# A change to a kernel

A Trainium2 kernel in raw Bass. Each change is traced through the code before it is run; then its result is given, and at the end why.

## The inputs

From the reference program:

~~~python
kernel_name = 'mk_gnn_ffn_d1_gnn_r8_f9ee32'
~~~

The reference program's inputs, by name, type and shape:

~~~text
x: float32 [6250, 256]
src: int32 [200000]
dst: int32 [200000]
edge_type_16: int32 [200000]
L0_gnn_relvectors: float32 [16, 256]
L0_gnn_w_ih: float32 [768, 256]
L0_gnn_w_hh: float32 [768, 256]
L0_gnn_b_ih: float32 [768]
L0_gnn_b_hh: float32 [768]
L0_ffn_Wg: float32 [256, 8]
L0_ffn_bg: float32 [8]
L0_ffn_W1: float32 [8, 256, 512]
L0_ffn_b1: float32 [8, 512]
L0_ffn_W2: float32 [8, 512, 256]
L0_ffn_b2: float32 [8, 256]
~~~

## The kernel

This version passes the check below. Parts that the changes do not touch are left out, as marked.

~~~python
from contextlib import ExitStack
import numpy as np
import concourse.bass as bass
from concourse import mybir
F32 = mybir.dt.float32
BF16 = mybir.dt.bfloat16
F16 = mybir.dt.float16
F32R = mybir.dt.float32r
I32 = mybir.dt.int32
I16 = mybir.dt.int16
U32 = mybir.dt.uint32
ALU = mybir.AluOpType
ACT = mybir.ActivationFunctionType
AX = mybir.AxisListType.X
ds = bass.ds
N, D, E, R = 6250, 256, 200000, 16
NE, H = 8, 512
KT = D // 128
HS = H // 128
EPS = 1e-5
CH = 128
GC = 4
GE = GC * CH
WIN = 64
STEP_G = 2
SC = STEP_G * GC
STEPS = -(-E // (STEP_G * GE))
GROUPS = STEPS * STEP_G
RT = -(-GROUPS // 128)
PARTS = 3
PD = PARTS * D
RING_S = 2
RING_G = RING_S * STEP_G
IDXR = 8
LEAD = 4
R3 = 3 * R
# ... lines 37 to 46 stand in the diff
LN_J = 8
PAIRS = NE * H // 256
LN_CH = LN_ROWS // LN_J
LN_REST = N - 128 * LN_ROWS
XB = 4
W1_CUTS = 4
HB = 3
BIG = 1.0e6
LIVE = 9 * T
OVER = LIVE
ZEROS = LIVE + WIN
ACOLS = LIVE + 2 * WIN
BANDS = 5
BT = TILES // BANDS
BW = -(-BT * T // WIN)
# ... lines 62 to 74 stand in the diff
    part = (np.arange(128)[:, None] // R == np.arange(PARTS)[None, :])
    cols = np.concatenate([limit, low, part], axis=1).astype(np.float32)
    t = np.arange(TILES)
    at = T * ((TILES - 1 - t) % (LIVE // T))
    band_at = T * (BT - 1 - t % BT)
    where = np.concatenate([at, np.where(at == 0, OVER, ZEROS), band_at, np.full(TILES, ZEROS)]).astype(np.int32)[None, :]
    return ident, ramp, np.ascontiguousarray(cols), where
def gnn_ffn_kernel(nc, x, src, dst, etype, rel, w_ih, w_hh, b_ih, b_hh, Wg, bg, W1, b1, W2, b2,
# ... lines 83 to 86 left out
    with ExitStack() as ctx:
        def sb(name, shape, dt=F32):
            return ctx.enter_context(nc.sbuf_tensor(name, shape, dt))
        def sem(name):
            return ctx.enter_context(nc.semaphore(name))
        ident = sb("ident", [128, 128])
        ident16 = sb("ident16", [128, 128], BF16)
        ramp = sb("ramp", [128, WIN + R3])
        cols = sb("cols", [128, 2 * RT + PARTS])
        limit, low, is_part = cols[:, 0:RT], cols[:, RT:2 * RT], cols[:, 2 * RT:2 * RT + PARTS]
        where = sb("where", [1, 4 * TILES], I32)
        ones = sb("ones", [128, 128])
        with nc.sbuf_tensor("stage", [128, 2 * NE * KT * H], F32) as stage:
# ... lines 100 to 105 left out
        rels = sb("rels", [R3, D], BF16)
        wg = sb("wg", [128, KT, NE])
        wgh = sb("wgh", [128, KT, NE], F32R)
        wgl = sb("wgl", [128, KT, NE], F32R)
# ... lines 110 to 112 left out
        bias = sb("bias", [128, 44])
        half_rz = sb("half_rz", [128, 4])
        b1c = bias[:, 0:32].rearrange("p (e s) -> p e s", e=NE)
        bihc = bias[:, 32:38]
        bhhc = bias[:, 38:44]
        src_t = sb("src_t", [128, GROUPS * GC], I16)
        dst_t = sb("dst_t", [128, GROUPS * GC], I16)
        typ_t = sb("typ_t", [128, GROUPS * GC], I16)
        base_i = sb("base_i", [1, GROUPS], I32)
        gmax = sb("gmax", [128, RT])
        gmin = sb("gmin", [128, RT])
        base = sb("base", [128, RT])
        viol = sb("viol", [128, 3, RT])
        vsum = sb("vsum", [128, 1])
        ok = sb("ok", [128, 1])
        flag = sb("flag", [1, 1], I32)
        acc = sb("acc", [128, KT, ACOLS])
# ... lines 130 to 163 left out
        nat = stage[:, o:o + 3 * RT * GE].rearrange("p (s r e) -> p s r e", s=3, r=RT)
        nat_i = nat.bitcast(I32)
        o += 3 * RT * GE
        tmin = stage[:, o:o + GE]
# ... lines 168 to 177 left out
        diag = gflat[:, 0:RT * 128]
        base_bc = gflat[:, RT * 128:2 * RT * 128]
        rel_rest = gflat[0:R3, 2 * RT * 128:2 * RT * 128 + D]
        rel_sum = gflat[0:R3, 2 * RT * 128 + D:2 * RT * 128 + 2 * D]
        turn = gflat[0:1, 3 * RT * 128:3 * RT * 128 + GROUPS]
        raw_rel = y[0:R3, 0, :]
        P = [ctx.enter_context(nc.psum_tensor(f"P{b}", [128, 512], F32)) for b in range(8)]
# ... lines 185 to 191 stand in the diff
        s_xc = [sem(f"s_xc{c}") for c in range(XB)]
        s_hst = [sem(f"s_hst{c}") for c in range(HB)]
        s_ln_var = sem("s_ln_var")
        s_ln_std = sem("s_ln_std")
# ... lines 196 to 201 left out
        s_natf = sem("s_natf")
        s_viol = sem("s_viol")
        s_violb = sem("s_violb")
        s_diag = sem("s_diag")
        s_baseb = sem("s_baseb")
        s_based = sem("s_based")
        s_tr = sem("s_tr")
        s_dst_out = sem("s_dst_out")
        s_tr_out = sem("s_tr_out")
        w1_high = sem("w1_high")
        w1_low = sem("w1_low")
        s_raw1 = sem("s_raw1")
# ... lines 214 to 219 stand in the diff
        counts_done = sem("counts_done")
        cts_ready = sem("cts_ready")
        agg_done = sem("agg_done")
        acc_added = sem("acc_added")
# ... lines 224 to 266 left out
        y_moved = sem("y_moved")
        dve_chain = sem("dve_chain")
        def table_whole(eng):
            for r in range(HB):
                eng.wait_ge(s_hst[r], 16 * len(range(r, LN_CH + 1, HB)))
        def chunk_rows(c):
            return (128, LN_J) if c < LN_CH else (LN_REST, 1)
        def paths(eng, fast, general):
            eng.wait_ge(s_flag, 1)
            bad = eng.value_load(flag[0:1, 0:1], min_val=0, max_val=2 * RT * 128)
# ... lines 277 to 280 left out
            eng.end_ifs()
        def no_steps(f, k):
            return None
# ... lines 284 to 296 stand in the diff
                sum_band(b)
                with eng.Fori(0, BT) as j:
                    t = b * BT + j
                    gru(t, no_steps)
                    tile(t, no_steps, False)
        block = ctx.enter_context(nc.Block())
        @block.sync
        def _(sp):
            def load_chunk(c):
                if c < LN_CH:
                    sp.dma_start(xc[:, c % XB, :, :], x_rows[:, c * LN_J:(c + 1) * LN_J, :]).then_inc(s_xc[c % XB], 16)
# ... lines 308 to 313 stand in the diff
            whole = E // GE - rows * 128
# ... lines 315 to 330 stand in the diff
                    sp.wait_ge(s_rest1, c + 1)
                    load_chunk(c + XB)
                sp.wait_ge(s_part3, c + 1)
                if c < LN_CH:
# ... lines 335 to 343 left out
            sp.wait_ge(w1_low, W1_CUTS)
            sp.dma_start(w2[:, :, :, :], W2.rearrange("e (s p) d -> p e s d", p=128)).then_inc(s_experts, 16)
            with sp.Fori(0, TILES - 1) as i:
# ... lines 347 to 351 left out
                sp.dma_start(node_rows(out, i), y[:, :, :]).then_inc(y_moved, 16)
            sp.wait_ge(moe_added, TILES * NE)
            sp.dma_start(node_rows(out, TILES - 1), y[:, :, :]).then_inc(y_moved, 16)
            sp.wait_ge(y_moved, 16 * (3 + TILES))
        @block.gpsimd
        def _(pool):
# ... lines 358 to 369 stand in the diff
            def gather(r, slot, g):
                for j in range(GC):
                    nc.gpsimd.indirect_dma_start(
                        out=ring[:, r, j, :], out_offset=None, in_=h_dram,
                        in_offset=bass.IndirectOffsetOnAxis(ap=idx[:, slot, g * GC + j:g * GC + j + 1], axis=0),
                    ).then_inc(gathered[r], 16)
            def fast():
# ... lines 377 to 383 left out
                with pool.Fori(0, (STEPS - 2 * RING_S) // SLOTS) as q:
                    for k in range(SLOTS):
                        pool.wait_ge(idx_ready, q * SLOTS + (2 * RING_S + k + 1))
                        for g in range(STEP_G):
                            n = (2 * RING_S + k) * STEP_G + g
                            pool.wait_ge(agg_done, q * (SLOTS * STEP_G) + (n - RING_G + 1))
# ... lines 390 to 400 left out
        def _(act):
# ... lines 402 to 406 left out
            for part in range(PARTS):
                act.dma_start(y[part * R:(part + 1) * R, 0, :], rel).then_inc(y_moved, 16)
            act.dma_start(wg[:, :, :], Wg.rearrange("(k p) e -> p k e", p=128)).then_inc(s_weights, 16)
            for j in range(2):
                act.dma_start(bgb[:, j * NE:(j + 1) * NE], bg.rearrange("(a e) -> a e", a=1).to_broadcast([128, NE])).then_inc(s_weights, 16)
            act.dma_start(b2s[:, :], b2).then_inc(s_weights, 16)
            outs = []
            def part2(c):
                np_, nj = chunk_rows(c)
                act.wait_ge(s_rest1, c + 1)
                nc.scalar.activation(hc[c % HB][0:np_, 0:nj, D:2 * D], res[0:np_, c % 2, 0:nj, :], ACT.Copy).then_inc(s_part2, 1)
            def out_table(q):
                n, r = divmod(q, RT)
                g = min(128, GROUPS - r * 128)
                act.wait_ge(s_tr, q + 1)
                o = (dst_t, src_t, typ_t)[n][:, r * 128 * GC:(r * 128 + g) * GC].rearrange("p (g j) -> p g j", j=GC)
                nc.scalar.activation(o, P[2 + q % 4][:, :].rearrange("p (j g) -> p g j", j=GC)[:, 0:g, :], ACT.Copy).then_inc(s_tr_out, 1)
            def out_weights(q):
                act.wait_ge(s_tr, 3 * RT + q + 1)
# ... lines 426 to 435 stand in the diff
                                               bias=nmr[0:np_, c % 2, j:j + 1], scale=rstd[0:np_, c % 2, j:j + 1])
                ins.then_inc(s_ln_h, 1)
                act.wait_ge(s_ln_h, c + 1)
# ... lines 439 to 450 stand in the diff
                if c in (4, 5):
                    for q in range(3):
                        out_weights((c - 4) * 3 + q)
            part2(LN_CH)
            def step(a, k):
                if not (isinstance(a, int) and a == STEPS - 1):
                    act.wait_ge(counts_done, a + 2)
                    nc.scalar.activation(cts[:, :], P[0][0:R3, 256:256 + STEP_G * WIN], ACT.Copy).then_inc(cts_ready, 1)
            b5 = P[5][:, 0:KT * T]
            def copy_hT(t):
                act.wait_ge(h_trans, t + 1)
                nc.scalar.activation(hT[:, :, :].rearrange("p k t -> p (k t)"), b5, ACT.Copy).then_inc(hT_ready, 1)
# ... lines 463 to 467 left out
            def gate_r(t):
                act.wait_ge(r_done, t + 1)
                for m in range(KT):
                    ins = nc.scalar.activation(rT[:, m, :], b5[:, m * T:(m + 1) * T], ACT.Tanh,
                                               bias=half_rz[:, m:m + 1], scale=0.5)
                ins.then_inc(r_ready, 1)
            def gate_z(t):
                act.wait_ge(z_done, t + 1)
                for m in range(KT):
                    ins = nc.scalar.activation(zT[:, m, :], b5[:, m * T:(m + 1) * T], ACT.Tanh,
                                               bias=half_rz[:, 2 + m:3 + m], scale=0.5)
# ... lines 479 to 487 left out
            def high_x2(t):
                act.wait_ge(x2_trans, t + 1)
                nc.scalar.activation(x2h[:, :, :].rearrange("p k t -> p (k t)"), b5, ACT.Copy).then_inc(x2h_ready, 1)
            def gru(t, run):
# ... lines 492 to 495 left out
                run(step, 0)
                gate_n(t)
                run(step, 1)
                root(t)
                high_x2(t)
            def split_w1(c):
                if c == 0:
# ... lines 503 to 509 stand in the diff
                    for s in range(HS):
                        p = e * (HS // 2) + s // 2
                        if s % 2 == 0:
                            act.wait_ge(l1_done, i * PAIRS + (p + 1))
                        ins = nc.scalar.activation(gT[:, e % 2, s, :], P[2 + p % 3][:, (s % 2) * T:(s % 2 + 1) * T], ACT.Gelu,
                                                   bias=b1c[:, e, s:s + 1])
                        if s % 2:
                            ins.then_inc(gelu_done, 1)
                gelu(0)
                act.wait_ge(mask_trans, i + 1)
                nc.scalar.activation(maskT[:, :], P[5][0:NE, 64:64 + T], ACT.Copy).then_inc(maskT_ready, 1)
                gelu(1)
                run(step, 0)
                for e in range(1, NE):
                    if e + 1 < NE:
                        gelu(e + 1)
                    if more and e == 1:
                        copy_hT(i + 1)
                    if more and e == 2:
                        bias_hn(i + 1)
                    if more and e == 4:
                        gate_r(i + 1)
                    if more and e == 5:
                        gate_n(i + 1)
                    if more and e == 6:
                        root(i + 1)
# ... lines 536 to 548 stand in the diff
                    with act.Fori(0, STEPS * BW) as v:
                        act.wait_ge(g_counts, b * (STEPS * BW) + v + 1)
                        nc.scalar.activation(cts[:, :], P[0][0:R3, 256:256 + STEP_G * WIN], ACT.Copy).then_inc(g_cts, 1)
# ... lines 552 to 554 left out
        def _(dve):
            count = [0]
            at = [0]
            LINKS = 12
            def link(ins, alone=False):
                count[0] += 1
                ins.then_inc(dve_chain, 1)
                dve.wait_ge(dve_chain, at[0] * LINKS + count[0])
                if alone:
                    dve.nop(nofuse=True)
            nc.vector.memset(zero[:, :], 0.0)
            nc.vector.memset(nat[:, 1:3, RT - 1, :], 0.0)
            nc.vector.memset(nat_i[:, 0, RT - 1, :], -1).then_inc(s_pads, 1)
            def statistics(c):
                np_, nj = chunk_rows(c)
                b = c % 2
                dve.wait_ge(s_xc[c % XB], 16 * (c // XB + 1))
                for j in range(nj):
                    ins = nc.vector.bn_stats(st[0:np_, j, :], xc[0:np_, c % XB, j, :])
                link(ins)
                for j in range(nj):
                    ins = nc.vector.bn_aggr(mv[0:np_, b, j, :], st[0:np_, j, :])
                link(ins)
                nc.vector.tensor_scalar_add(var[0:np_, b, 0:nj], mv[0:np_, b, 0:nj, 1], EPS).then_inc(s_ln_var, 1)
            def coefficients(c):
                np_, nj = chunk_rows(c)
                b = c % 2
                dve.wait_ge(s_ln_std, c + 1)
                if c >= 2:
                    dve.wait_ge(s_ln_h, c - 1)
                link(nc.vector.reciprocal(rstd[0:np_, b, 0:nj], std[0:np_, b, 0:nj]))
                nc.vector.scalar_tensor_tensor(nmr[0:np_, b, 0:nj], mv[0:np_, b, 0:nj, 0], -1.0, rstd[0:np_, b, 0:nj],
                                               ALU.mult, ALU.mult).then_inc(s_ln_coef, 1)
                dve.wait_ge(s_ln_coef, c + 1)
            def part3(c):
                np_, nj = chunk_rows(c)
# ... lines 591 to 665 stand in the diff
            nc.vector.memset(ok[:, :], 0.0).then_inc(s_flag, 1)
            def lay_indices(a, slot):
                col = (a * (-SC) + (STEPS - 1) * SC) if not isinstance(a, int) else (STEPS - 1 - a) * SC
                nc.vector.tensor_copy(idx[:, slot, :], src_t[:, ds(col, SC)]).then_inc(idx_ready, 1)
            def build(a, k):
                col = (a * (-SC) + (STEPS - 1) * SC) if not isinstance(a, int) else (STEPS - 1 - a) * SC
                nc.vector.tensor_tensor(onehot[:, k % 2, :, :],
                                        dst_t[:, ds(col, SC)].unsqueeze(2).to_broadcast([128, SC, WIN]),
                                        ramp[:, 0:WIN].unsqueeze(1).to_broadcast([128, SC, WIN]), ALU.is_equal)
                nc.vector.tensor_tensor(onetype[:, k % 2, :, :],
                                        typ_t[:, ds(col, SC)].unsqueeze(2).to_broadcast([128, SC, R3]),
                                        ramp[:, WIN:WIN + R3].unsqueeze(1).to_broadcast([128, SC, R3]), ALU.is_equal).then_inc(onehots, 1)
            def step(a, k):
                last = isinstance(a, int) and a == STEPS - 1
                if not last:
                    if not (isinstance(a, int) and a == 0):
                        dve.wait_ge(agg_done, a * STEP_G)
                    build(a + 1, k + 1)
                if not isinstance(a, int) or a + LEAD < STEPS:
                    lay_indices(a + LEAD, (k + LEAD) % IDXR)
                g0 = (a * (-STEP_G) + (STEPS - 1) * STEP_G) if not isinstance(a, int) else (STEPS - 1 - a) * STEP_G
                starts = [dve.value_load(base_i[0:1, ds(g0 + g, 1)], min_val=0, max_val=LIVE - 1) for g in range(STEP_G)]
                for g in range(STEP_G):
                    dve.wait_ge(agg_done, a * STEP_G + (g + 1))
                    if g or not (isinstance(a, int) and a == 0):
                        dve.wait_ge(acc_added, a * STEP_G + g)
                    w = acc[:, :, ds(starts[g], WIN)]
                    got = P[g][:, 0:KT * WIN].rearrange("p (k n) -> p k n", k=KT)
                    nc.vector.tensor_tensor(w, got, w, ALU.add).then_inc(acc_added, 1)
            banded = [0]
            def take_sums(t):
# ... lines 697 to 700 left out
                nc.vector.tensor_tensor(red[:, :, 0:WIN], acc[:, :, ds(at_over, WIN)], red[:, :, 0:WIN], ALU.add).then_inc(red_ready, 1)
# ... lines 702 to 711 left out
            def add_rhn(t):
                dve.wait_ge(r_ready, t + 1)
                dve.wait_ge(hn_ready, t + 1)
                nc.vector.scalar_tensor_tensor(oT[:, :, :], rT[:, :, :], 1.0, oT[:, :, :], ALU.add, ALU.mult).then_inc(rhn_ready, 1)
            def add_in(t):
# ... lines 717 to 719 left out
                nc.vector.scalar_tensor_tensor(flat_o, flat_o, 0.5, P[5][:, 0:KT * T], ALU.mult, ALU.add).then_inc(pre_n, 1)
            def blend(t):
# ... lines 722 to 725 left out
                nc.vector.scalar_tensor_tensor(oT[:, :, :], oT[:, :, :], 0.5, rT[:, :, :], ALU.mult, ALU.add).then_inc(gru_ready, 1)
            def residual(t):
# ... lines 728 to 730 left out
                nc.vector.tensor_tensor(x1f, P[5][0:SUB, :], x1f, ALU.add).then_inc(x1_ready, 1)
# ... lines 732 to 739 left out
            def second_norm(t):
                dve.wait_ge(std_ready, t + 1)
                link(nc.vector.reciprocal(rstd[0:SUB, 0, 0:2], std[0:SUB, 0, 0:2]))
                for j in range(2):
                    ins = nc.vector.tensor_scalar(x2n[:, j, :], x1[:, j, :], mv[0:SUB, 0, j, 0:1], rstd[0:SUB, 0, j:j + 1],
                                                  ALU.subtract, ALU.mult)
                ins.then_inc(x2n_ready, 1)
            def low_x2(t):
                dve.wait_ge(x2h_ready, t + 1)
                nc.vector.tensor_tensor(x2l[:, :, :].rearrange("p k t -> p (k t)"), P[5][:, 0:KT * T],
# ... lines 750 to 756 stand in the diff
                add_rhn(t)
                run(step, 0)
                add_in(t)
                blend(t)
                run(step, 1)
                residual(t)
# ... lines 763 to 769 stand in the diff
                link(nc.vector.tensor_tensor(scores[:, :, :].rearrange("p j e -> p (j e)"), P[5][0:SUB, 0:2 * NE],
                                             bgb[0:SUB, :], ALU.add), alone=True)
                for j in range(2):
# ... lines 773 to 796 left out
                dve.wait_ge(y_moved, i * 16 + 16 * 3)
                nc.vector.tensor_tensor(y[:, :, :].rearrange("p j d -> p (j d)"), P[5][0:SUB, :],
                                        x1[:, :, :].rearrange("p j d -> p (j d)"), ALU.add).then_inc(y_ready, 1)
                dve.wait_ge(y_ready, i + 1)
                add_expert(0)
                for e in range(1, NE):
                    if more and e == 5:
                        add_in(i + 1)
                    if more and e == 6:
# ... lines 806 to 812 stand in the diff
                    if more and e == 5:
                        blend(i + 1)
                    if more and e == 6:
                        second_norm(i + 1)
                    if more and e == 7:
# ... lines 818 to 820 left out
                assert not more or count[0] == links_before[0] + LINKS, count[0] - links_before[0]
            links_before = [0]
            def fast():
# ... lines 824 to 832 stand in the diff
                def sum_band(b):
                    first_s = b * STEPS
                    with dve.Fori(0, STEPS // RING_S) as q:
# ... lines 836 to 838 left out
                        with dve.Fori(0, RING_S) as r:
                            s = q * RING_S + r
                            nc.vector.tensor_tensor(onetype[:, 0, :, :],
                                                    typ_t[:, ds(s * SC, SC)].unsqueeze(2).to_broadcast([128, SC, R3]),
                                                    ramp[:, WIN:WIN + R3].unsqueeze(1).to_broadcast([128, SC, R3]), ALU.is_equal).then_inc(g_type, 1)
                            with dve.Fori(0, BW) as w:
# ... lines 845 to 847 left out
                                nc.vector.tensor_tensor(onehot[:, 0, :, :],
                                                        dst_t[:, ds(s * SC, SC)].unsqueeze(2).to_broadcast([128, SC, WIN]),
                                                        ramp_w[:, :].unsqueeze(1).to_broadcast([128, SC, WIN]), ALU.is_equal).then_inc(g_onehot, 1)
                                dve.wait_ge(g_onehot, v + 1)
                                nc.vector.tensor_scalar_add(ramp_w[:, :], ramp_w[:, :], float(WIN)).then_inc(g_ramp, 1)
                                dve.wait_ge(g_agg, v + 1)
                                win = acc[:, :, ds(w * WIN, WIN)]
                                for g in range(STEP_G):
                                    if g:
                                        dve.wait_ge(g_half, v + 1)
                                    got = P[g][:, 0:KT * WIN].rearrange("p (k n) -> p k n", k=KT)
                                    nc.vector.tensor_tensor(win, got, win, ALU.add).then_inc((g_half, g_added)[g], 1)
                                dve.wait_ge(g_added, v + 1)
                            dve.wait_ge(g_ramp, (first_s + s) * (BW + 1) + b + (BW + 1))
                            nc.vector.tensor_scalar_add(ramp_w[:, :], ramp_w[:, :], -float(BW * WIN)).then_inc(g_ramp, 1)
# ... lines 863 to 869 stand in the diff
            pe.wait_ge(s_ones, 1)
            pe.wait_ge(s_viol, 1)
            nc.tensor.matmul(P[0][:, 0:1], ones[:, :], vsum[:, :], start=True, stop=True).then_inc(s_violb, 1)
            pe.wait_ge(s_diag, 1)
            nc.tensor.matmul(P[1][:, :], ones[:, :], diag, start=True, stop=True).then_inc(s_baseb, 1)
            q = 0
            def bank_free(q):
                if q >= 4:
                    pe.wait_ge(s_dst_out if q < 4 + RT else s_tr_out, q - 3 if q < 4 + RT else q - 3 - RT)
            for n in range(3):
                if n:
                    pe.wait_ge(s_natf, n)
                for r in range(RT):
# ... lines 883 to 885 left out
                    ins.then_inc(s_tr, 1)
                    q += 1
            pe.wait_ge(s_wnat, 16 * 5)
            for n in range(2):
                for m in range(3):
                    bank_free(q)
                    for k in range(KT):
                        for b in range(2):
                            at = k * 256 + b * 128
                            ins = nc.tensor.transpose(P[2 + q % 4][:, at:at + 128], wnat[:, n, 2 * m + b, k * 128:(k + 1) * 128], ident[:, :])
                    ins.then_inc(s_tr, 1)
                    q += 1
            nc.tensor.transpose(P[6][:, 0:44], bias_rows[:, :], ident[0:44, 0:44]).then_inc(s_bias, 1)
            pe.wait_ge(s_tr_out, q - RT)
            pe.wait_ge(s_weights, 16 * 4)
            def products(r, k, g):
                for f in range(KT):
                    to = P[g][:, f * WIN:(f + 1) * WIN]
                    for part in range(PARTS):
                        at = part * D + f * 128
# ... lines 906 to 935 left out
            def step(a, k):
                sums(a, k)
                next_counts(a, k)
            def transpose_h(t, before=None):
# ... lines 940 to 942 left out
                for k in range(KT):
                    for j in range(2):
                        at = k * T + j * SUB
# ... lines 946 to 972 left out
            def transpose_gru(t):
                pe.wait_ge(gru_ready, t + 1)
                for j in range(2):
                    for k in range(KT):
                        at = j * D + k * 128
                        ins = nc.tensor.transpose(P[5][0:SUB, at:at + 128], oT[:, k, j * SUB:(j + 1) * SUB], ident[:, :])
                ins.then_inc(gru_trans, 1)
            def transpose_x2(t):
                pe.wait_ge(x2n_ready, t + 1)
                for k in range(KT):
                    for j in range(2):
                        at = k * T + j * SUB
                        ins = nc.tensor.transpose(P[5][:, at:at + SUB], x2n[:, j, k * 128:(k + 1) * 128], ident[0:SUB, 0:SUB])
                ins.then_inc(x2_trans, 1)
            def gru(t, run):
# ... lines 988 to 991 left out
                run(step, 0)
                gate_in(t)
                run(step, 1)
                transpose_gru(t)
# ... lines 996 to 1002 stand in the diff
                    for n, (a, b, k) in enumerate(ops):
                        ins = nc.tensor.matmul(P[5][0:SUB, j * NE:(j + 1) * NE], a[:, k, j * SUB:(j + 1) * SUB],
                                               b[:, k, :], start=(n == 0), stop=(n == len(ops) - 1))
# ... lines 1006 to 1043 left out
                for e in range(1, NE):
# ... lines 1045 to 1052 left out
                    run(sums, e)
                    if more and e == 1:
                        transpose_h(i + 1, lambda: pe.wait_ge(y_ready, i + 1))
                    if more and e == 2:
                        gate_hn(i + 1)
                    if more and e == 7:
# ... lines 1059 to 1071 stand in the diff
                        for r in range(RING_S):
                            for g in range(STEP_G):
                                pe.wait_ge(gathered[r * STEP_G + g], n * (16 * GC) + 16 * GC)
                            s = n * RING_S + r
# ... lines 1076 to 1104 left out
~~~

## The check

Each version is built for the chip and then run in the instruction-level simulator with its race detector on. The run must end, and the outputs must be finite and agree with the reference within bounds. A version can fail by a data race, a semaphore race, a deadlock, NaN or inf, wrong values, a read of memory that it has not written, or a refusal by the build. The simulator fills memory that was never written with NaN and refuses most reads of bytes that still belong to an earlier tile. The race detector takes semaphore waits and drains, with what follows from them, as order. Queue order serves between TensorE's matmuls and transposes, except in the row-tile case below; on another engine it does not order a compute instruction's write after an earlier compute instruction's read, whatever the distance. It also counts as data races, when nothing orders them, two engines on one PSUM bank and 32-partition quadrant, reads included; two matmuls from different row tiles of one tiling mode into one bank and quadrant; and two Pool instructions in which different Q7 cores both read or both write the same 16 partitions, the cores being counted from each operand's start partition. A wait on an engine's compute instruction covers its earlier compute instructions. Most reads of SBUF or PSUM bytes last written under another tensor's name are refused, padding included.

## Change 1, to the kernel above

~~~diff
--- before.py
+++ after.py
@@ -37,10 +37,10 @@
 SUB = 125
 T = 2 * SUB
 TILES = N // T
-FIRST = 8
+FIRST = 6
 SLOTS = 8
 READ_AT = 4
-FIRST_READ = 6
+FIRST_READ = 5
 LOOPED = (STEPS - FIRST) // SLOTS
 LAST_SLOTS = (STEPS - FIRST) % SLOTS
 LN_ROWS = N // 128
@@ -62,13 +62,13 @@
 assert N % T == 0 and LN_ROWS % LN_J == 0 and FIRST % 2 == 0 and SLOTS % IDXR == 0
 assert (STEPS - RING_S * 2) % SLOTS == 0 and STEPS % RING_S == 0 and SLOTS % (2 * RING_S) == 0
 assert TILES == BANDS * BT and BW * WIN <= OVER
-assert LOOPED == TILES - 2 and LAST_SLOTS == READ_AT
+assert LOOPED == TILES - 2 and READ_AT <= LAST_SLOTS
 def shape_constants():
     ident = np.eye(128, dtype=np.float32)
     ramp = np.tile(np.concatenate([np.arange(WIN), np.arange(R3) % R]).astype(np.float32), (128, 1))
     g = np.arange(RT * 128)
     a = STEPS - 1 - np.minimum(g // STEP_G, STEPS - 1)
-    reads = np.array([FIRST_READ] + [FIRST + SLOTS * i + READ_AT for i in range(TILES - 1)])
+    reads = np.array([FIRST_READ] + [FIRST + SLOTS * i + READ_AT for i in range(TILES - 2)] + [STEPS])
     begun = (reads[None, :] <= a[:, None]).sum(1)
     limit = (N - T * begun).reshape(RT, 128).T
     low = np.maximum(limit - LIVE, 0)
@@ -185,7 +185,7 @@
         s_const = sem("s_const")
         s_ones = sem("s_ones")
         s_pads = sem("s_pads")
-        s_nat = sem("s_nat")
+        s_nat = [sem(f"s_nat{n}") for n in range(3)]
         s_wnat = sem("s_wnat")
         s_weights = sem("s_weights")
         s_experts = sem("s_experts")
@@ -214,6 +214,7 @@
         s_flag = sem("s_flag")
         s_bias = sem("s_bias")
         s_zero = sem("s_zero")
+        s_small = sem("s_small")
         gathered = [sem(f"gathered{r}") for r in range(RING_G)]
         idx_ready = sem("idx_ready")
         onehots = sem("onehots")
@@ -284,13 +285,14 @@
         def tile_loop(eng, step, first_tile, tile, between=None):
             for a in range(FIRST_READ):
                 step(a, a)
-                if between and 1 <= a <= W1_CUTS:
-                    between(a - 1)
-            first_tile(0, lambda f, k: f(FIRST_READ + k, FIRST_READ + k))
+                if between and a < W1_CUTS:
+                    between(a)
+            first_tile(0, lambda f, k: f(FIRST_READ + k, FIRST_READ + k) if FIRST_READ + k < FIRST else None)
             with eng.Fori(0, LOOPED) as i:
                 tile(i, lambda f, k: f(i * SLOTS + (FIRST + k), FIRST + k), True)
             i = LOOPED
-            tile(i, lambda f, k: f(i * SLOTS + FIRST + k, FIRST + k) if k < LAST_SLOTS else None, True)
+            tile(i, lambda f, k: f(i * SLOTS + FIRST + k, FIRST + k) if k < READ_AT else None, True,
+                 range(READ_AT, LAST_SLOTS))
             tile(i + 1, no_steps, False)
         def by_bands(eng, sum_band, gru, tile):
             with eng.Fori(0, BANDS) as b:
@@ -308,6 +310,7 @@
                 else:
                     sp.dma_start(xc[0:LN_REST, c % XB, 0, :], x[128 * LN_ROWS:N, :]).then_inc(s_xc[c % XB], 16)
             load_chunk(0)
+            load_chunk(1)
             for to, a in ((ident, c_ident), (ramp, c_ramp), (cols, c_cols), (where, c_where)):
                 sp.dma_start(to[:, :], a).then_inc(s_const, 16)
             rows = RT - 1
@@ -315,16 +318,17 @@
             left = E - (rows * 128 + whole) * GE
             for n, a in enumerate((dst, src, etype)):
                 sp.dma_start(nat_i[:, n, 0:rows, :],
-                             a[0:rows * 128 * GE].rearrange("(r p e) -> p r e", p=128, e=GE)).then_inc(s_nat, 16)
+                             a[0:rows * 128 * GE].rearrange("(r p e) -> p r e", p=128, e=GE)).then_inc(s_nat[n], 16)
                 if n == 0:
                     sp.wait_ge(s_pads, 1)
                 at = rows * 128 * GE
                 sp.dma_start(nat_i[0:whole, n, rows, :],
-                             a[at:at + whole * GE].rearrange("(p e) -> p e", e=GE)).then_inc(s_nat, 16)
+                             a[at:at + whole * GE].rearrange("(p e) -> p e", e=GE)).then_inc(s_nat[n], 16)
                 at += whole * GE
                 sp.dma_start(nat_i[whole:whole + 1, n, rows, 0:left],
-                             a[at:at + left].rearrange("(p e) -> p e", p=1)).then_inc(s_nat, 16)
-                load_chunk(n + 1)
+                             a[at:at + left].rearrange("(p e) -> p e", p=1)).then_inc(s_nat[n], 16)
+                if n < 2:
+                    load_chunk(n + 2)
             for c in range(LN_CH + 1):
                 np_, nj = chunk_rows(c)
                 if c + XB <= LN_CH:
@@ -358,12 +362,12 @@
             nc.gpsimd.memset(ones[:, :], 1.0).then_inc(s_ones, 1)
             for c in range(LN_CH + 1):
                 np_, nj = chunk_rows(c)
+                if c == LN_CH:
+                    pool.wait_ge(s_tr, 3 * RT + 6)
+                    nc.gpsimd.memset(acc[:, :, :], 0.0).then_inc(s_zero, 1)
                 pool.wait_ge(s_part1, c + 1)
                 if c >= 2:
                     pool.wait_ge(s_part3, c - 1)
-                if c == LN_CH:
-                    pool.wait_ge(s_tr, 3 * RT + 6)
-                    nc.gpsimd.memset(acc[:, :, :], 0.0).then_inc(s_zero, 1)
                 nc.gpsimd.tensor_tensor(res[0:np_, c % 2, 0:nj, :], xc[0:np_, c % XB, 0:nj, :],
                                         hc[c % HB][0:np_, 0:nj, 0:D], ALU.subtract).then_inc(s_rest1, 1)
             table_whole(pool)
@@ -426,10 +430,15 @@
                 w, m = (wihT, whhT)[q // 3], q % 3
                 nc.scalar.activation(w[:, :, m * 256:(m + 1) * 256],
                                      P[2 + (3 * RT + q) % 4][:, :].rearrange("p (k m) -> p k m", k=KT), ACT.Copy).then_inc(s_tr_out, 1)
-            for c in range(LN_CH + 1):
+            def roots(c):
                 np_, nj = chunk_rows(c)
                 act.wait_ge(s_ln_var, c + 1)
                 nc.scalar.activation(std[0:np_, c % 2, 0:nj], var[0:np_, c % 2, 0:nj], ACT.Sqrt).then_inc(s_ln_std, 1)
+            roots(0)
+            for c in range(LN_CH + 1):
+                np_, nj = chunk_rows(c)
+                if c < LN_CH:
+                    roots(c + 1)
                 act.wait_ge(s_ln_coef, c + 1)
                 for j in range(nj):
                     ins = nc.scalar.activation(xc[0:np_, c % XB, j, :], xc[0:np_, c % XB, j, :], ACT.Identity,
@@ -439,12 +448,11 @@
                 if c >= HB:
                     act.wait_ge(s_hst[c % HB], 16 * (c // HB))
                 nc.scalar.activation(hc[c % HB][0:np_, 0:nj, 0:D], xc[0:np_, c % XB, 0:nj, :], ACT.Copy).then_inc(s_part1, 1)
-                if c == 1:
-                    act.wait_ge(s_nat, 16 * 9)
-                    for n in (1, 2):
-                        nc.scalar.activation(nat[:, n, :, :], nat_i[:, n, :, :], ACT.Copy).then_inc(s_natf, 1)
                 if c:
                     part2(c - 1)
+                if c in (1, 2):
+                    act.wait_ge(s_nat[c], 16 * 3)
+                    nc.scalar.activation(nat[:, c, :, :], nat_i[:, c, :, :], ACT.Copy).then_inc(s_natf, 1)
                 if c in (3, 4):
                     for r in range(RT):
                         out_table((c - 2) * RT + r)
@@ -503,7 +511,7 @@
                     act.wait_ge(s_raw1, 16)
                 e = c * NE // W1_CUTS
                 nc.scalar.activation(w1h[:, e:e + NE // W1_CUTS, :, :], raw1[:, e:e + NE // W1_CUTS, :, :], ACT.Copy).then_inc(w1_high, 1)
-            def tile(i, run, more):
+            def tile(i, run, more, extra=()):
                 def gelu(e):
                     if e >= 2:
                         act.wait_ge(l2_done, i * NE + (e - 1))
@@ -536,13 +544,18 @@
                     if more and e == 7:
                         high_x2(i + 1)
                     run(step, e)
+                    if e == READ_AT - 1:
+                        for k in extra:
+                            step(i * SLOTS + FIRST + k, FIRST + k)
                     if more and e == 4:
                         gate_z(i + 1)
             def fast():
+                act.wait_ge(s_small, 1)
                 act.wait_ge(counts_done, 1)
                 nc.scalar.activation(cts[:, :], P[0][0:R3, 256:256 + STEP_G * WIN], ACT.Copy).then_inc(cts_ready, 1)
                 tile_loop(act, step, gru, tile, split_w1)
             def general():
+                act.wait_ge(s_small, 1)
                 for c in range(W1_CUTS):
                     split_w1(c)
                 def sum_band(b):
@@ -591,75 +604,78 @@
                 dve.wait_ge(s_part2, c + 1)
                 nc.vector.tensor_tensor(hc[c % HB][0:np_, 0:nj, 2 * D:PD], res[0:np_, c % 2, 0:nj, :],
                                         hc[c % HB][0:np_, 0:nj, D:2 * D], ALU.subtract).then_inc(s_part3, 1)
+            def edge_windows():
+                dve.wait_ge(s_nat[0], 16 * 3)
+                link(nc.vector.tensor_copy(nat[:, 0, :, :], nat_i[:, 0, :, :]))
+                nc.vector.tensor_reduce(gmax[:, :], nat[:, 0, :, :], AX, ALU.max)
+                link(nc.vector.tensor_scalar(tmin[:, :], nat[:, 0, RT - 1, :], 0.0, BIG, ALU.is_lt, ALU.mult))
+                link(nc.vector.tensor_tensor(tmin[:, :], tmin[:, :], nat[:, 0, RT - 1, :], ALU.add))
+                nc.vector.tensor_reduce(gmin[:, RT - 1:RT], tmin[:, :], AX, ALU.min)
+                nc.vector.tensor_reduce(gmin[:, 0:RT - 1], nat[:, 0, 0:RT - 1, :], AX, ALU.min)
+                link(nc.vector.tensor_scalar(base[:, :], gmax[:, :], -float(WIN - 1), 0.0, ALU.add, ALU.max))
+                dve.wait_ge(s_const, 16 * 4)
+                nc.vector.tensor_tensor(viol[:, 0, :], gmin[:, :], base[:, :], ALU.is_lt)
+                nc.vector.tensor_tensor(viol[:, 1, :], gmax[:, :], limit, ALU.is_ge)
+                link(nc.vector.tensor_scalar(viol[:, 2, :], gmax[:, :], 0.0, None, ALU.is_ge))
+                link(nc.vector.tensor_tensor(low, low, viol[:, 2, :], ALU.mult))
+                link(nc.vector.tensor_tensor(viol[:, 2, :], base[:, :], low, ALU.is_lt))
+                nc.vector.tensor_reduce(vsum[:, :], viol[:, :, :].rearrange("p a b -> p (a b)"), AX, ALU.add).then_inc(s_viol, 1)
+            def bases():
+                dve.wait_ge(s_violb, 1)
+                link(nc.vector.tensor_scalar(ok[:, :], P[0][:, 0:1], 0.5, None, ALU.is_lt))
+                link(nc.vector.tensor_scalar(base[:, :], base[:, :], ok[:, 0:1], None, ALU.mult))
+                for r in range(RT):
+                    ins = nc.vector.tensor_scalar(diag[:, r * 128:(r + 1) * 128], ident[:, :], base[:, r:r + 1], None, ALU.mult)
+                ins.then_inc(s_diag, 1)
+            def places():
+                dve.wait_ge(s_baseb, 1)
+                groups = P[1][0:1, 0:GROUPS]
+                link(nc.vector.tensor_scalar(turn, groups, float(LIVE), -float(LIVE), ALU.is_ge, ALU.mult))
+                link(nc.vector.tensor_tensor(turn, turn, groups, ALU.add))
+                link(nc.vector.tensor_copy(base_i[:, :], turn))
+                link(nc.vector.tensor_scalar(turn, turn, float(LIVE), -float(LIVE), ALU.is_ge, ALU.mult))
+                link(nc.vector.tensor_tensor(base_i[:, :], turn, base_i[:, :], ALU.add))
+                link(nc.vector.tensor_copy(base_bc[:, :], P[1][:, :]))
+            def targets():
+                for r in range(RT):
+                    g = min(128, GROUPS - r * 128)
+                    dve.wait_ge(s_tr, r + 1)
+                    nc.vector.tensor_tensor(dst_t[:, r * 128 * GC:(r * 128 + g) * GC].rearrange("p (g j) -> p g j", j=GC),
+                                            P[2 + r % 4][:, :].rearrange("p (j g) -> p g j", j=GC)[:, 0:g, :],
+                                            base_bc[:, r * 128:r * 128 + g].unsqueeze(2).to_broadcast([128, g, GC]),
+                                            ALU.subtract).then_inc(s_dst_out, 1)
+                link(nc.vector.tensor_copy(flag[:, :], P[0][0:1, 0:1]))
+            def small_weights():
+                dve.wait_ge(y_moved, 16 * 3)
+                link(nc.vector.tensor_copy(rels[:, :], raw_rel))
+                link(nc.vector.tensor_tensor(rel_rest, raw_rel, rels[:, :], ALU.subtract))
+                link(nc.vector.tensor_scalar(rel_sum, rels[:, :], is_part[0:R3, 0:1], None, ALU.mult))
+                for part in (1, 2):
+                    link(nc.vector.tensor_copy(rels[:, :], rel_rest))
+                    link(nc.vector.tensor_tensor(rel_rest, rel_rest, rels[:, :], ALU.subtract))
+                    link(nc.vector.scalar_tensor_tensor(rel_sum, rels[:, :], is_part[0:R3, part:part + 1], rel_sum, ALU.mult, ALU.add))
+                link(nc.vector.tensor_copy(rels[:, :], rel_sum))
+                nc.vector.tensor_copy(ident16[:, :], ident[:, :])
+                dve.wait_ge(s_weights, 16 * 4)
+                link(nc.vector.tensor_copy(wgh[:, :, :], wg[:, :, :]))
+                link(nc.vector.tensor_tensor(wgl[:, :, :], wg[:, :, :], wgh[:, :, :], ALU.subtract))
+                dve.wait_ge(s_bias, 1)
+                link(nc.vector.tensor_copy(bias[:, :], P[6][:, 0:44]))
+                link(nc.vector.tensor_tensor(half_rz[:, :], bihc[:, 0:4], bhhc[:, 0:4], ALU.add))
+                nc.vector.tensor_scalar(half_rz[:, :], half_rz[:, :], 0.5, None, ALU.mult).then_inc(s_small, 1)
             statistics(0)
             statistics(1)
             coefficients(0)
-            dve.wait_ge(s_nat, 16 * 9)
-            link(nc.vector.tensor_copy(nat[:, 0, :, :], nat_i[:, 0, :, :]))
-            nc.vector.tensor_reduce(gmax[:, :], nat[:, 0, :, :], AX, ALU.max)
-            link(nc.vector.tensor_scalar(tmin[:, :], nat[:, 0, RT - 1, :], 0.0, BIG, ALU.is_lt, ALU.mult))
-            link(nc.vector.tensor_tensor(tmin[:, :], tmin[:, :], nat[:, 0, RT - 1, :], ALU.add))
-            nc.vector.tensor_reduce(gmin[:, RT - 1:RT], tmin[:, :], AX, ALU.min)
-            nc.vector.tensor_reduce(gmin[:, 0:RT - 1], nat[:, 0, 0:RT - 1, :], AX, ALU.min)
-            link(nc.vector.tensor_scalar(base[:, :], gmax[:, :], -float(WIN - 1), 0.0, ALU.add, ALU.max))
-            dve.wait_ge(s_const, 16 * 4)
-            nc.vector.tensor_tensor(viol[:, 0, :], gmin[:, :], base[:, :], ALU.is_lt)
-            nc.vector.tensor_tensor(viol[:, 1, :], gmax[:, :], limit, ALU.is_ge)
-            link(nc.vector.tensor_scalar(viol[:, 2, :], gmax[:, :], 0.0, None, ALU.is_ge))
-            link(nc.vector.tensor_tensor(low, low, viol[:, 2, :], ALU.mult))
-            link(nc.vector.tensor_tensor(viol[:, 2, :], base[:, :], low, ALU.is_lt))
-            nc.vector.tensor_reduce(vsum[:, :], viol[:, :, :].rearrange("p a b -> p (a b)"), AX, ALU.add).then_inc(s_viol, 1)
-            coefficients(1)
-            statistics(2)
-            dve.wait_ge(s_violb, 1)
-            link(nc.vector.tensor_scalar(ok[:, :], P[0][:, 0:1], 0.5, None, ALU.is_lt))
-            link(nc.vector.tensor_scalar(base[:, :], base[:, :], ok[:, 0:1], None, ALU.mult))
-            for r in range(RT):
-                ins = nc.vector.tensor_scalar(diag[:, r * 128:(r + 1) * 128], ident[:, :], base[:, r:r + 1], None, ALU.mult)
-            ins.then_inc(s_diag, 1)
-            part3(0)
-            coefficients(2)
-            statistics(3)
-            dve.wait_ge(s_baseb, 1)
-            groups = P[1][0:1, 0:GROUPS]
-            link(nc.vector.tensor_scalar(turn, groups, float(LIVE), -float(LIVE), ALU.is_ge, ALU.mult))
-            link(nc.vector.tensor_tensor(turn, turn, groups, ALU.add))
-            link(nc.vector.tensor_copy(base_i[:, :], turn))
-            link(nc.vector.tensor_scalar(turn, turn, float(LIVE), -float(LIVE), ALU.is_ge, ALU.mult))
-            link(nc.vector.tensor_tensor(base_i[:, :], turn, base_i[:, :], ALU.add))
-            link(nc.vector.tensor_copy(base_bc[:, :], P[1][:, :]))
-            for r in range(RT):
-                g = min(128, GROUPS - r * 128)
-                dve.wait_ge(s_tr, r + 1)
-                nc.vector.tensor_tensor(dst_t[:, r * 128 * GC:(r * 128 + g) * GC].rearrange("p (g j) -> p g j", j=GC),
-                                        P[2 + r % 4][:, :].rearrange("p (j g) -> p g j", j=GC)[:, 0:g, :],
-                                        base_bc[:, r * 128:r * 128 + g].unsqueeze(2).to_broadcast([128, g, GC]),
-                                        ALU.subtract).then_inc(s_dst_out, 1)
-            part3(1)
-            coefficients(3)
-            link(nc.vector.tensor_copy(flag[:, :], P[0][0:1, 0:1]))
-            dve.wait_ge(y_moved, 16 * 3)
-            link(nc.vector.tensor_copy(rels[:, :], raw_rel))
-            link(nc.vector.tensor_tensor(rel_rest, raw_rel, rels[:, :], ALU.subtract))
-            link(nc.vector.tensor_scalar(rel_sum, rels[:, :], is_part[0:R3, 0:1], None, ALU.mult))
-            for part in (1, 2):
-                link(nc.vector.tensor_copy(rels[:, :], rel_rest))
-                link(nc.vector.tensor_tensor(rel_rest, rel_rest, rels[:, :], ALU.subtract))
-                link(nc.vector.scalar_tensor_tensor(rel_sum, rels[:, :], is_part[0:R3, part:part + 1], rel_sum, ALU.mult, ALU.add))
-            link(nc.vector.tensor_copy(rels[:, :], rel_sum))
-            link(nc.vector.tensor_copy(ident16[:, :], ident[:, :]))
-            dve.wait_ge(s_weights, 16 * 4)
-            link(nc.vector.tensor_copy(wgh[:, :, :], wg[:, :, :]))
-            link(nc.vector.tensor_tensor(wgl[:, :, :], wg[:, :, :], wgh[:, :, :], ALU.subtract))
-            for c in range(4, LN_CH + 1):
-                statistics(c)
-                part3(c - 2)
-                coefficients(c)
-            part3(LN_CH - 1)
-            dve.wait_ge(s_bias, 1)
-            link(nc.vector.tensor_copy(bias[:, :], P[6][:, 0:44]))
-            link(nc.vector.tensor_tensor(half_rz[:, :], bihc[:, 0:4], bhhc[:, 0:4], ALU.add))
-            link(nc.vector.tensor_scalar(half_rz[:, :], half_rz[:, :], 0.5, None, ALU.mult))
+            between = {0: edge_windows, 1: bases, 2: places, 3: targets}
+            for c in range(LN_CH + 1):
+                if c + 2 <= LN_CH:
+                    statistics(c + 2)
+                if c + 1 <= LN_CH:
+                    coefficients(c + 1)
+                if c in between:
+                    between[c]()
+                if c:
+                    part3(c - 1)
             part3(LN_CH)
             dve.wait_ge(s_zero, 1)
             dve.wait_ge(s_tr_out, 2 * RT)
@@ -750,7 +766,7 @@
                                         x2h[:, :, :].rearrange("p k t -> p (k t)"), ALU.subtract).then_inc(x2l_ready, 1)
             def gru(t, run):
                 if banded[0]:
-                    at[0], count[0] = t, links_prep
+                    at[0], count[0] = t, links_prep[0]
                 if run is not no_steps:
                     dve.wait_ge(acc_added, FIRST_READ * STEP_G)
                 take_sums(t)
@@ -763,7 +779,7 @@
                 second_norm(t)
                 low_x2(t)
                 links_before[0] = count[0]
-            def tile(i, run, more):
+            def tile(i, run, more, extra=()):
                 at[0] = i
                 count[0] = links_before[0]
                 dve.wait_ge(scores_done, i + 1)
@@ -806,7 +822,10 @@
                         residual(i + 1)
                     run(step, e)
                     if more and e == READ_AT - 1:
-                        dve.wait_ge(acc_added, i * (SLOTS * STEP_G) + (FIRST + READ_AT) * STEP_G)
+                        for k in extra:
+                            step(i * SLOTS + FIRST + k, FIRST + k)
+                        if run is not no_steps:
+                            dve.wait_ge(acc_added, i * (SLOTS * STEP_G) + (FIRST + READ_AT + len(extra)) * STEP_G)
                         take_sums(i + 1)
                     if more and e == 4:
                         add_rhn(i + 1)
@@ -824,9 +843,14 @@
                 for a in range(LEAD):
                     lay_indices(a, a)
                 build(0, 0)
+                small_weights()
+                links_prep[0] = count[0]
                 tile_loop(dve, step, gru, tile, split_w1)
             def general():
                 at[0], banded[0] = 0, 2
+                count[0] = links_before_paths
+                small_weights()
+                assert count[0] == links_prep[0]
                 for c in range(W1_CUTS):
                     split_w1(c)
                 nc.vector.tensor_scalar_add(ramp_w[:, :], ramp[:, 0:WIN], float(N - BT * T)).then_inc(g_ramp, 1)
@@ -863,7 +887,8 @@
                     dve.wait_ge(g_ramp, (first_s + STEPS) * (BW + 1) + b + 1)
                     nc.vector.tensor_scalar_add(ramp_w[:, :], ramp_w[:, :], -float(BT * T)).then_inc(g_ramp, 1)
                 by_bands(dve, sum_band, gru, tile)
-            links_prep = count[0]
+            links_prep = [0]
+            links_before_paths = count[0]
             paths(dve, fast, general)
         @block.tensor
         def _(pe):
@@ -996,7 +1021,7 @@
                 transpose_x2(t)
                 pe.wait_ge(w1_low, W1_CUTS)
                 pe.wait_ge(s_experts, 16)
-            def tile(i, run, more):
+            def tile(i, run, more, extra=()):
                 pe.wait_ge(x2l_ready, i + 1)
                 for j in range(2):
                     ops = [(a, b, k) for k in range(KT) for a, b in ((x2h, wgh), (x2h, wgl), (x2l, wgh))]
@@ -1059,13 +1084,18 @@
                         transpose_x2(i + 1)
                     layer2(e)
                     run(next_counts, e)
+                    if e == READ_AT - 1:
+                        for k in extra:
+                            step(i * SLOTS + FIRST + k, FIRST + k)
                     if more and e == 4:
                         gate_z(i + 1)
             def fast():
+                pe.wait_ge(s_small, 1)
                 pe.wait_ge(onehots, 1)
                 relation_counts(0).then_inc(counts_done, 1)
                 tile_loop(pe, step, gru, tile)
             def general():
+                pe.wait_ge(s_small, 1)
                 def sum_band(b):
                     with pe.Fori(0, STEPS // RING_S) as q:
                         n = b * (STEPS // RING_S) + q
~~~

### Trace

1. The hunks, in order.
   - FIRST goes 8→6 and FIRST_READ 6→5. The assert now asks `READ_AT <= LAST_SLOTS`, and `reads` ends in `[STEPS]`.
   - `s_nat` becomes three semaphores, and `s_small` is new.
   - `tile_loop` splits W1 after steps 0..3, guards the first tile's steps, and passes `extra` steps.
   - SP loads chunk 1 early, counts each of dst/src/etype on its own semaphore, and loads chunks 2 and 3 after n=0 and n=1.
   - Pool zeroes `acc` before its last `s_part1`/`s_part3` waits.
   - ACT takes square roots one chunk ahead (`roots`) and converts `nat` 1 and 2 in chunks 1 and 2, after `part2`.
   - ACT, DVE and PE tiles take `extra`. ACT and PE wait `s_small` in both paths.
   - DVE preparation is regrouped into functions. `small_weights` moves behind the flag, and `links_prep` becomes a list.

2. Constants. STEPS = ceil(200000/1024) = 196, GROUPS 392, RT 4, TILES 25, LN_CH 6, LN_REST 106. (196-6)//8 = 23 = TILES-2, and 190%8 = 6, so 4 <= 6 holds. FIRST is even. `reads` has 1+23+1 = 25 entries: 5, 10, 18, ..., 186, 196.

3. Which steps run? Steps 0..4 run first, then step 5 in the first tile (k=1 gives 6, not below 6). The loop covers 6..189. The last looped tile runs 190..193, with extras 194 and 195. Each runs once on ACT, PE and DVE, since all three use the same `tile_loop`.

4. Do reads match the table? Tile 0 waits `acc_added` 5*2 = 10. Tile i+1 waits 16i+20 = 2(10+8i). For i=23: 368+(6+4+2)*2 = 392 = 2*196. The limit table agrees with the program order, and input that violates it sets the flag for the general path.

5. Ring slots. `lay_indices(a + LEAD, (k + LEAD) % IDXR)` uses k congruent to a modulo 8, and parity is kept. The largest looped a is 189, +4 = 193. Integers stop at 191+4 = 195, so `idx_ready` reaches 196, which Pool expects.

6. Can the extras block? At e=3 PE does `sums(193)`, `layer2(3)`, `next_counts(193)`, then step 194. ACT's step 193 waits `counts_done` 195, issued before the extras. ACT's step 194 waits 196, issued by PE in its own step 194. PE's step 195 wants the counts ACT copies in step 194. DVE builds 194 in step 193 and 195 in step 194. DVE holds back only the work after step 3, while PE's `layer2(3)` needs `gelu(3)`, issued by ACT at e=2. No cycle. Extras use no `link`, so the LINKS assert keeps 12.

7. SP loads. SP waits `s_pads` once in n=0, before every padded row, and DVE's memsets wait for nothing. Each `s_nat[n]` gets three DMAs and is awaited at 48, the full sum, so all bytes are in. Chunks 0..3 are each loaded once, and chunks 4..6 follow `s_rest1` 1..3.

8. The LN pipeline on DVE is stat0, stat1, coef0; [stat2, coef1, edge]; [stat3, coef2, bases, part3(0)]; [stat4, coef3, places, part3(1)]; [stat5, coef4, targets, part3(2)]; [stat6, coef5, part3(3)]; [coef6, part3(4)]; part3(5); part3(6).
   - Is `var[0]` overwritten by stat2 while ACT reads it? coef0 waited `s_ln_std` 1, so the root is done. `mv[0]` is closed by `dve.wait_ge(s_ln_coef, c + 1)`.
   - Is `std[b]` overwritten too early? `roots(c+1)` runs after ACT waited `s_ln_coef` c, which follows the reciprocal of c-1.
   - `rstd`/`nmr` of c-2 are guarded by `dve.wait_ge(s_ln_h, c - 1)`.

9. Deadlock there? ACT c=0 needs stat1, already issued before coef0. ACT c=1 needs stat2. DVE coef2 needs `s_ln_std` 3, the first thing in ACT c=1. ACT c=2 needs stat3, behind `edge_windows`, which needs only `s_nat[0]` and `s_const`. ACT c=3 needs stat4, behind `bases` (PE's `s_violb`) and part3(0). Chunk 4 needs `s_rest1` 1. Chunk 5 needs part3(0) and chunk 6 needs part3(1), both earlier than their statistics.
   ACT c=3 `out_table(4..7)` needs PE's q=4..7, which wait `s_dst_out` 1..4 from `targets`. `targets` comes after coef4, and coef4 needs `roots(4)`, at the head of ACT c=3. part3(2) then needs `part2(2)`, placed before `out_table`. ACT c=5 needs stat6, before coef5. coef6 needs `roots(6)`, the head of ACT c=5. All satisfied.

10. `s_natf`: ACT c=1 converts src and c=2 etype, in the order PE waits 1 and 2. Both come before `out_table` at c=3, so q=4..11 can proceed.

11. Pool's zeroing. It waits `s_tr` 18 first. PE's q=17 needs `s_tr_out` 10, reached in ACT c=4, and nothing up to there needs `s_rest1` 7. Does anything else share `acc`'s bytes that only `s_part1` 7 protected? The alias lines are left out. Chunk 6's `xc`, `hc` and `res` are used after the memset in either order, so they cannot lie there. DVE reads the zeros after `s_zero`.

12. Preparation data. `bases` follows `s_violb`, which follows the `viol` reduction. `places` follows `s_baseb`. `base_bc` and `base_i` are linked before `targets`. The `flag` link completes after the `dst_t` writes. `ident` is read after `s_const` in `edge_windows`. P[0] and P[1] are not rewritten by PE until after the flag.

13. `small_weights`. It waits `y_moved` 48 (three ACT DMAs), `s_weights` 64 (four DMAs) and `s_bias`. No output DMA can raise `y_moved` before a tile. It reads P[6] while PE stands at `pe.wait_ge(s_small, 1)`, so there is no bank conflict. `ident16` has no link of its own, but later links and `s_small` cover it. PE, the reader of `rels`/`wgh`/`wgl`, and ACT, the reader of `bias`/`half_rz`, both wait `s_small`. DVE's read of `bgb` follows its own `s_weights` wait.
    `rel_rest` and `rel_sum` lie in `gflat`, whose backing is left out. The 1928 columns used fit a `gT` of 2000, and ACT writes `gT` only in tiles, far behind `s_small`. Whether Pool's early gathers or SP's W1 load touch those bytes is not printed.

14. Link counts. Fast sets `links_prep[0]` after `small_weights`. General resets `count[0]` to `links_before_paths` and repeats the same calls. The assert needs `fast` traced first. The body of `paths` is left out, but its argument order suggests that. `gru` with `banded` uses `links_prep[0]`, matching the chain at t=0.

15. W1 splits at a=0..3. ACT's split 0 waits `s_raw1` after step 0 and DVE's follows its own step 0, whose build feeds PE's step 0. All four splits precede PE's `w1_low` wait. `s_small` orders the writes of `w1h` after the bias transpose.

16. Weighing. Counts, last-trip values and cross-engine waits all close in the printed lines. The riskiest new access is the delayed `small_weights` reading P[6] and writing `rels` while other engines enter the paths, closed by `pe.wait_ge(s_small, 1)` and the same wait on ACT. The residue is hidden aliasing around `acc` and `gflat`, which would be a race. The forecast is a pass.

Verdict before the run: it passes the check (chance of passing: 80 in 100).

### Result

The version passed the check.

## Why change 1 passed

A near version deadlocked:

~~~text
DeadlockException: Deadlock detected!
simulate(): machine quiescent with 7 timeline(s) still parked — deadlock:
  Core 0: PE waits for ACT, ACT waits for PE.
  The program has branches, so an instruction said to be still to come may never run.
  Core 0: PE is stuck at I-5421 (EventSemaphore, just before kernel.py:929): cts_ready (Sem147) is 194 and must be >= 195. ACT I-1045 (Activation, kernel.py:469) would add 1, but ACT is stuck at it; 1 more instruction would add to it.
[cut]
~~~

From that version to this one (the hunks that bear on the fault; 4 others are left out):

~~~diff
--- before.py
+++ after.py
@@ -292,9 +292,6 @@
                 tile(i, lambda f, k: f(i * SLOTS + (FIRST + k), FIRST + k), True)
             i = LOOPED
-            def last_steps(f, k):
-                for s in range(k, LAST_SLOTS if k == READ_AT - 1 else k + 1):
-                    if k < READ_AT:
-                        f(i * SLOTS + FIRST + s, FIRST + s)
-            tile(i, last_steps, True)
+            tile(i, lambda f, k: f(i * SLOTS + FIRST + k, FIRST + k) if k < READ_AT else None, True,
+                 range(READ_AT, LAST_SLOTS))
             tile(i + 1, no_steps, False)
         def by_bands(eng, sum_band, gru, tile):
@@ -1019,5 +1022,5 @@
                 pe.wait_ge(w1_low, W1_CUTS)
                 pe.wait_ge(s_experts, 16)
-            def tile(i, run, more):
+            def tile(i, run, more, extra=()):
                 pe.wait_ge(x2l_ready, i + 1)
                 for j in range(2):
@@ -1082,4 +1085,7 @@
                     layer2(e)
                     run(next_counts, e)
+                    if e == READ_AT - 1:
+                        for k in extra:
+                            step(i * SLOTS + FIRST + k, FIRST + k)
                     if more and e == 4:
                         gate_z(i + 1)
~~~

The change could most easily break at steps 194 and 195, which no longer fit the slots before the last read, in the first tile after the loop. On PE a step is split: `run(sums, e)` comes before `layer2(e)`, and `run(next_counts, e)` after it.

The passing version runs the extras through `for k in extra:` with a whole `step(...)` (`sums(a, k)` then `next_counts(a, k)`), placed after `run(next_counts, e)`. PE has therefore issued the counts of 194 before it asks for their copy.

The near version's `last_steps` applied its range to whichever function it was given. At k=3, `sums` ran for 193, 194 and 195 before any `next_counts`. ACT's copy in step 193 waits `act.wait_ge(counts_done, a + 2)`, i.e. 195, which only `next_counts(193)` supplies, and that stood behind `sums(194)` in PE's own stream.

The message fits: `cts_ready` is 194 (one initial copy plus steps 0 to 192), PE needs 195, and ACT is stuck at the Activation that would add it. PE's wait inside `sums` is left out, so pinning it to `sums(194)` is likely; the count matches.

The deciding rule comes from the code and the message: a wait must not precede, on its own engine, the instruction its producer waits for.

On a chip. No chip run of this version is shown, and a pass in the simulator leaves that open.

The trace in hindsight. The forecast was right. Step 6 decided it: it sets out `sums(193)`, `layer2(3)`, `next_counts(193)`, then step 194, and pairs ACT's waits for `counts_done` 195 and 196 with PE's increments, exactly the order the near version lost. Steps 3 and 4 recount correctly: extras 194 and 195, and 368 + 24 = 392. No step's conclusion is false, but step 3's "last looped tile" is a wrong name: steps 190 to 195 run in the tile traced after the loop, with `i = LOOPED`. Steps 11 (bytes sharing `acc`), 13 (backing of `gflat`) and 14 (body of `paths`) rested on left-out lines. The build settles step 14, since `assert count[0] == links_prep[0]` would fail if `general` were traced first. The pass settles the other two only for the path and input the check ran; which path that was is not printed.

To carry over. When leftover software-pipeline steps are appended to a last tile, check on an engine that splits a step into a consuming and a producing half that each extra step runs both halves in turn, after the previous step's producing half.
